# A change to a kernel

A Trainium2 kernel in raw Bass for eight cores. Each change is traced through the code before it is run; then its result is given, and at the end why.

## The inputs

From the reference program:

~~~python
kernel_name = 'mk_dlrm_tower_d1_rec_r8_3e640b'
~~~

The reference program's inputs, by name, type and shape, before any split over the cores:

~~~text
dense_ctx: float32 [2048, 16]
ids: int32 [2048, 32]
tbl_0: float32 [1250, 64]
tbl_1: float32 [1250, 64]
tbl_2: float32 [1000, 64]
tbl_3: float32 [12500, 64]
tbl_4: float32 [125000, 64]
tbl_5: float32 [1250, 64]
tbl_6: float32 [1000, 64]
tbl_7: float32 [1250, 64]
tbl_8: float32 [1250, 64]
tbl_9: float32 [125000, 64]
tbl_10: float32 [1000, 64]
tbl_11: float32 [12500, 64]
tbl_12: float32 [1000, 64]
tbl_13: float32 [1000, 64]
tbl_14: float32 [125000, 64]
tbl_15: float32 [1000, 64]
tbl_16: float32 [1000, 64]
tbl_17: float32 [12500, 64]
tbl_18: float32 [1250, 64]
tbl_19: float32 [1000, 64]
tbl_20: float32 [12500, 64]
tbl_21: float32 [1000, 64]
tbl_22: float32 [1250, 64]
tbl_23: float32 [1000, 64]
tbl_24: float32 [1000, 64]
tbl_25: float32 [1000, 64]
tbl_26: float32 [1250, 64]
tbl_27: float32 [1250, 64]
tbl_28: float32 [12500, 64]
tbl_29: float32 [12500, 64]
tbl_30: float32 [1000, 64]
tbl_31: float32 [1000, 64]
W_top1: float32 [512, 512]
b_top1: float32 [512]
W_top2: float32 [512, 256]
b_top2: float32 [256]
W_top3: float32 [256, 1]
L0_rec_kernel: float32 [64, 496, 64]
~~~

## The kernel

This version passes the check below.

~~~python
from contextlib import ExitStack
import numpy as np
import concourse.bass as bass
from concourse import mybir
F32 = mybir.dt.float32
I32 = mybir.dt.int32
U32 = mybir.dt.uint32
ALU = mybir.AluOpType
ACT = mybir.ActivationFunctionType
CORES = 8
BATCH, FIELDS, DIM, DENSE = 2048, 32, 64, 16
H1, H2 = 512, 256
N = BATCH // CORES
SUBS = N // 128
PAIRS = FIELDS * (FIELDS - 1) // 2
PHASES = FIELDS // 2
Z_BLOCKS = (PAIRS + DENSE) // 128
H1_BLOCKS, H2_BLOCKS = H1 // 128, H2 // 128
T_SLOTS = 3
PROD_SLOTS = 8
Z_BANK_PHASES = (1, 3, 5)
LOOKUP_FIELDS = {0: (2, 6), 2: (10, 12), 4: (13, 15), 6: (16, 19)}
LOOKUP_PHASES = list(LOOKUP_FIELDS)
LOOKUP_CHUNKS = 8
ORDER = [f for f in range(FIELDS) if all(f not in pair for pair in LOOKUP_FIELDS.values())]
for phase, pair in LOOKUP_FIELDS.items():
    ORDER[2 * phase:2 * phase] = pair
def pair_row(r, c):
    r, c = sorted((ORDER[r], ORDER[c]))
    return r * (FIELDS - 1) - r * (r - 1) // 2 + c - r - 1
def units_in_order():
    units = []
    for m in range(1, PHASES):
        left = list(range(m))
        if len(units) % 2:
            units.append((m, left.pop(min(1, m - 1))))
        if len(left) % 2:
            left = left[1:] + left[:1] if left[0] == 0 else left
        units += [(m, k) for k in left]
    return units
UNITS = units_in_order()
TAILS = PHASES // 2
K_COLS = len(UNITS) * 2 * DIM
def unit_col(m, k):
    return (m * (m - 1) // 2 + k) * 2 * DIM
def tail_col(t):
    return K_COLS + t * DIM
def plan():
    items = [(b[0], (a, b), None) for a, b in zip(UNITS[::2], UNITS[1::2])]
    half = max(i for i, item in enumerate(items) if item[0] <= PHASES // 2 - 1) + 1
    items.insert(half, (PHASES // 2 - 1, None, 0))
    items.append((PHASES - 1, None, 1))
    z_rows = [None] * (Z_BLOCKS * 128)
    for i, (_, units, group) in enumerate(items):
        bank, place = divmod(i // 2, 16)
        for q in range(4):
            row = 128 * (2 * bank + i % 2) + 32 * q + 2 * place
            if units is None:
                t = 4 * group + q
                z_rows[row] = pair_row(4 * t, 4 * t + 1)
                z_rows[row + 1] = pair_row(4 * t + 2, 4 * t + 3)
            else:
                m, k = units[q % 2]
                c = 2 * m + q // 2
                z_rows[row] = pair_row(2 * k, c)
                z_rows[row + 1] = pair_row(2 * k + 1, c)
    for j in range(2):
        for q in range(4):
            for e in range(2):
                z_rows[128 * (2 + j) + 32 * q + 30 + e] = PAIRS + 8 * j + 2 * q + e
    assert sorted(z_rows) == list(range(PAIRS + DENSE))
    return items, z_rows
HALVES = (slice(0, 64), slice(64, 128))
ITEM_LIST, Z_ROWS = plan()
ITEMS = len(ITEM_LIST)
FIRST_ITEM = [min(i for i, x in enumerate(ITEM_LIST) if x[0] >= m) for m in range(PHASES)]
POOL_ITEMS = [50, 54, 58]
def one_hots_before(item):
    chunks = [(n, j) for n in (2, 3) for j in range(LOOKUP_CHUNKS)]
    return chunks[4:][2 * item - 2:2 * item] if item else chunks[:4]
def transposed_before(p):
    return max(0, FIRST_ITEM[p] - (0 if p < 5 else 1 if p < 8 else 2))
def transpose_before(item):
    return [p for p in range(1, PHASES) if transposed_before(p) == item]
def gather_after(p, field):
    last = transposed_before(p) - 8
    return last if field else (last + transposed_before(p - 1) - 8) // 2
def by_vector(i):
    return i + 1 - sum(j <= i for j in POOL_ITEMS)
def wait_multiplied(engine, i, vector_sem, pool_sem):
    if i in POOL_ITEMS:
        engine.wait_ge(pool_sem, POOL_ITEMS.index(i) + 1)
    else:
        engine.wait_ge(vector_sem, by_vector(i))
def dlrm_tower(nc, ids, lookup_ids, lookup_rows, tables, lookup_tables, k_phases, k_tails, w1, b1, w2, b2, w3, dense,
               sel_in, ident_in, y_out):
    ctx = ExitStack()
    with ctx:
        def sb(name, shape, dt=F32):
            return ctx.enter_context(nc.sbuf_tensor(name, shape, dt))
        def psum(name, shape):
            return ctx.enter_context(nc.psum_tensor(name, shape, F32))
        def sem(name):
            return ctx.enter_context(nc.semaphore(name))
        k_sb = sb("k_sb", [128, K_COLS + TAILS * DIM])
        idx = sb("idx", [128, PHASES * 2 * SUBS], I32)
        wanted = sb("wanted", [128, len(LOOKUP_PHASES), 2, N], I32)
        row_of = sb("row_of", [128, LOOKUP_CHUNKS])
        stage = sb("stage", [128, PHASES, SUBS, 2, DIM])
        looked_in = sb("looked_in", [128, len(LOOKUP_PHASES), 2, LOOKUP_CHUNKS, DIM])
        e_t = sb("e_t", [128, PHASES, N])
        e_tail = sb("e_tail", [128, TAILS, N])
        prod = sb("prod", [128, PROD_SLOTS // 2, 4, 2, N])
        one_hot = [prod[:, 2 * n:2 * n + 2].rearrange("p a q j n -> p (a q j) n").rearrange(
            "p (c f) n -> p c f n", f=2) for n in range(2)]
        one_hot += [k_sb[:, unit_col(m, 0):unit_col(m, 0) + LOOKUP_CHUNKS * 2 * N].rearrange(
            "p (c f n) -> p c f n", c=LOOKUP_CHUNKS, f=2) for m in (13, 10)]
        t_sb = sb("t_sb", [128, 4, N])
        w1_sb = sb("w1_sb", [128, Z_BLOCKS, H1])
        w2_sb = sb("w2_sb", [128, H1_BLOCKS, H2])
        w3_sb = sb("w3_sb", [128, H2_BLOCKS])
        b1_sb = sb("b1_sb", [128, H1_BLOCKS])
        b2_sb = sb("b2_sb", [128, H2_BLOCKS])
        z_sb = sb("z_sb", [128, Z_BLOCKS, N])
        dense_sb = sb("dense_sb", [128, 2, N])
        h1_sb = sb("h1_sb", [128, H1_BLOCKS, N])
        h2_sb = sb("h2_sb", [128, H2_BLOCKS, N])
        y_sb = sb("y_sb", [1, N])
        sel = sb("sel", [128, 62])
        ident = sb("ident", [128, 128])
        t_ps = psum("t_ps", [128, T_SLOTS, 4, N])
        z_ps = psum("z_ps", [128, 2, N])
        e_ps = psum("e_ps", [128, 2, N])
        ident_loaded = sem("ident_loaded")
        sel_loaded = sem("sel_loaded")
        idx_loaded = sem("idx_loaded")
        rows_loaded = sem("rows_loaded")
        wanted_loaded = [sem(f"wanted_loaded{p}") for p in LOOKUP_PHASES]
        lookups_loaded = [sem(f"lookups_loaded{p}") for p in LOOKUP_PHASES]
        one_hot_ready = sem("one_hot_ready")
        k_loaded = [sem(f"k_loaded{m}") for m in range(PHASES)]
        dense_zeroed = sem("dense_zeroed")
        dense_loaded = sem("dense_loaded")
        mlp_weights_loaded = sem("mlp_weights_loaded")
        gathered = [sem(f"gathered{p}") for p in range(PHASES)]
        transposed = sem("transposed")
        e_t_ready = sem("e_t_ready")
        e_tail_ready = sem("e_tail_ready")
        items_formed = sem("items_formed")
        items_multiplied = sem("items_multiplied")
        items_copied = sem("items_copied")
        pool_multiplied = sem("pool_multiplied")
        items_summed = sem("items_summed")
        z_stored = sem("z_stored")
        h1_formed = sem("h1_formed")
        h1_stored = sem("h1_stored")
        h2_formed = sem("h2_formed")
        h2_stored = sem("h2_stored")
        y_formed = sem("y_formed")
        y_stored = sem("y_stored")
        y_written = sem("y_written")
        def e_out(p):
            return (z_ps if p in Z_BANK_PHASES else e_ps)[:, 0, :]
        def h1_out(n):
            return t_ps[:, 2, n, :]
        def prod_slot(i):
            return prod[:, i // 2 % (PROD_SLOTS // 2), :, i % 2, :]
        def by_pairs(chunks):
            return chunks.rearrange("p (a b) n -> p a b n", b=2)
        def rows_of(i):
            _, units, group = ITEM_LIST[i]
            if units is None:
                return by_pairs(e_tail[:, 4 * group:4 * group + 4, :])
            first, second = units[0][1], units[1][1]
            return e_t[:, first:second + 1:second - first, :].unsqueeze(1).to_broadcast([128, 2, 2, N])
        block = ctx.enter_context(nc.Block())
        @block.gpsimd
        def _(pool):
            nc.gpsimd.memset(dense_sb[:], 0.0).then_inc(dense_zeroed, 1)
            pool.wait_ge(idx_loaded, 16)
            for p in range(PHASES):
                if p in LOOKUP_PHASES:
                    continue
                for field in range(2):
                    if p >= 8:
                        pool.wait_ge(items_formed, gather_after(p, field))
                    elif p >= 5:
                        pool.wait_ge(e_t_ready, p - 3 + field)
                    for sub in range(SUBS):
                        column = (p * 2 + field) * SUBS + sub
                        pool.indirect_dma_start(
                            stage[:, p, sub, field, :], None, tables[2 * p + field],
                            bass.IndirectOffsetOnAxis(
                                ap=idx[:, column:column + 1].bitcast(U32), axis=0),
                        ).then_inc(gathered[p], 16)
            for n, i in enumerate(POOL_ITEMS):
                pool.wait_ge(items_summed, i // 2 * 2 - PROD_SLOTS + 2)
                pool.wait_ge(items_copied, n + 1)
                nc.gpsimd.tensor_tensor(
                    by_pairs(prod_slot(i)), by_pairs(t_sb[:]), rows_of(i), ALU.mult
                ).then_inc(pool_multiplied, 1)
        @block.sync
        def _(sp):
            def load_k(m):
                sp.dma_start(k_sb[:, unit_col(m, 0):unit_col(m, m)], k_phases[m]
                             ).then_inc(k_loaded[m], 16)
            def load_lookup(n):
                sp.dma_start(wanted[:, n], lookup_ids[:, n]).then_inc(wanted_loaded[n], 16)
                sp.dma_start(looked_in[:, n], lookup_tables[n]).then_inc(lookups_loaded[n], 16)
            sp.dma_start(idx[:], ids).then_inc(idx_loaded, 16)
            sp.dma_start(row_of[:], lookup_rows).then_inc(rows_loaded, 16)
            load_lookup(0)
            sp.wait_ge(lookups_loaded[0], 16)
            sp.dma_start(ident[:], ident_in).then_inc(ident_loaded, 16)
            load_lookup(1)
            load_k(1)
            sp.wait_ge(lookups_loaded[1], 16)
            load_k(2)
            load_k(3)
            load_lookup(2)
            load_k(4)
            sp.dma_start(sel[:], sel_in).then_inc(sel_loaded, 16)
            sp.wait_ge(lookups_loaded[2], 16)
            load_lookup(3)
            for m in range(5, 7):
                load_k(m)
            sp.wait_ge(dense_zeroed, 1)
            for q in range(4):
                sp.dma_start(dense_sb[32 * q + 30:32 * q + 32], dense[q]).then_inc(dense_loaded, 16)
            for m in range(7, PHASES):
                sp.wait_ge(e_t_ready, m - 3)
                load_k(m)
                if m == 7:
                    sp.dma_start(k_sb[:, K_COLS:], k_tails).then_inc(k_loaded[0], 16)
            for to, source in ((w1_sb, w1), (w2_sb, w2), (w3_sb, w3), (b1_sb, b1), (b2_sb, b2)):
                sp.dma_start(to[:], source).then_inc(mlp_weights_loaded, 16)
        @block.tensor
        def _(pe):
            def transpose_phase(p):
                before = p - 2 if p in Z_BANK_PHASES else p - 1 if p - 1 not in Z_BANK_PHASES else p - 2
                if before >= 0:
                    pe.wait_ge(e_tail_ready, before + 1)
                if p in LOOKUP_PHASES:
                    look_up(p)
                    return
                pe.wait_ge(gathered[p], 2 * SUBS * 16)
                for sub in range(SUBS):
                    last = nc.tensor.transpose(e_out(p)[:, sub * 128:(sub + 1) * 128],
                                               stage[:, p, sub].rearrange("p f d -> p (f d)"), ident[:])
                last.then_inc(transposed, 1)
            def look_up(p):
                n = LOOKUP_PHASES.index(p)
                pe.wait_ge(lookups_loaded[n], 16)
                for j in range(LOOKUP_CHUNKS):
                    pe.wait_ge(one_hot_ready, n * LOOKUP_CHUNKS + j + 1)
                    for field, here in enumerate(HALVES):
                        last = nc.tensor.matmul(e_out(p)[here], looked_in[:, n, field, j],
                                                one_hot[n][:, j, field],
                                                start=j == 0, stop=j == LOOKUP_CHUNKS - 1)
                last.then_inc(transposed, 1)
            def form(i):
                phase, units, group = ITEM_LIST[i]
                slot = i % T_SLOTS
                pe.wait_ge(e_t_ready, phase + 1)
                if i >= T_SLOTS:
                    wait_multiplied(pe, i - T_SLOTS, items_multiplied, items_copied)
                if units is None:
                    pe.wait_ge(k_loaded[0], 16)
                    for q in range(4):
                        t = 4 * group + q
                        col = tail_col(t)
                        for odd, here in enumerate(HALVES):
                            rows, m = HALVES[1 - odd], 2 * t + odd
                            last = nc.tensor.matmul(t_ps[here, slot, q, :], k_sb[rows, col:col + DIM],
                                                    e_t[rows, m, :], start=q % 2 == 0, stop=q % 2 == 1)
                else:
                    for m in sorted({m for m, _ in units}):
                        pe.wait_ge(k_loaded[m], 16)
                    for b, (m, k) in enumerate(units):
                        col = unit_col(m, k)
                        for a, rows in enumerate(HALVES):
                            last = nc.tensor.matmul(t_ps[:, slot, 2 * a + b, :],
                                                    k_sb[rows, col:col + 2 * DIM], e_t[rows, m, :],
                                                    start=b == 0, stop=b == 1)
                last.then_inc(items_formed, 1)
            def sum_two(i):
                if i == 0:
                    pe.wait_ge(sel_loaded, 16)
                    pe.wait_ge(e_tail_ready, Z_BANK_PHASES[-1] + 1)
                if i == 32:
                    pe.wait_ge(z_stored, 2)
                bank, place = divmod(i // 2, 16)
                selector = sel[:, 30 - 2 * place:62 - 2 * place]
                two = prod[:, i // 2 % (PROD_SLOTS // 2)]
                for j in range(2):
                    wait_multiplied(pe, i + j, items_multiplied, pool_multiplied)
                for q in range(4):
                    last = nc.tensor.matmul(z_ps[32 * q:32 * q + 32], selector, two[:, q],
                                            start=place == 0, stop=place == 15 or i == ITEMS - 2)
                last.then_inc(items_summed, 2)
            def h1_step(n, b, starts):
                return nc.tensor.matmul(h1_out(n), w1_sb[:, b, n * 128:(n + 1) * 128], z_sb[:, b, :],
                                        start=starts and b == 0 and n % 2 == 0,
                                        stop=b == Z_BLOCKS - 1 and n % 2 == 1)
            def h1_first_half(banks):
                for n in banks:
                    for b in range(Z_BLOCKS // 2):
                        h1_step(n, b, True)
            def mlp_end():
                for b in range(Z_BLOCKS // 2, Z_BLOCKS):
                    pe.wait_ge(z_stored, b + 1)
                    for n in range(H1_BLOCKS):
                        last = h1_step(n, b, False)
                        if b == Z_BLOCKS - 1 and n % 2:
                            last.then_inc(h1_formed, 2)
                for b in range(H1_BLOCKS):
                    pe.wait_ge(h1_stored, b + 1)
                    for j in range(H2_BLOCKS):
                        last = nc.tensor.matmul(t_ps[:, 0, 2 * j, :], w2_sb[:, b, j * 128:(j + 1) * 128],
                                                h1_sb[:, b, :], start=b == 0, stop=b == H1_BLOCKS - 1)
                        if b == H1_BLOCKS - 1:
                            last.then_inc(h2_formed, 1)
                for j in range(H2_BLOCKS):
                    pe.wait_ge(h2_stored, j + 1)
                    last = nc.tensor.matmul(t_ps[0:1, 1, 0, :], w3_sb[:, j:j + 1], h2_sb[:, j, :],
                                            start=j == 0, stop=j == H2_BLOCKS - 1)
                last.then_inc(y_formed, 1)
            look_up(0)
            pe.wait_ge(ident_loaded, 16)
            for i in range(ITEMS):
                for p in transpose_before(i):
                    transpose_phase(p)
                form(i)
                if i % 4 == 3 and i > 3:
                    sum_two(i - 7)
                    sum_two(i - 5)
            sum_two(ITEMS - 6)
            sum_two(ITEMS - 4)
            pe.wait_ge(mlp_weights_loaded, 5 * 16)
            pe.wait_ge(items_multiplied, by_vector(ITEMS - 3))
            h1_first_half((0, 1))
            sum_two(ITEMS - 2)
            h1_first_half((2, 3))
            mlp_end()
        @block.vector
        def _(dve):
            def multiply(i):
                if i >= PROD_SLOTS:
                    dve.wait_ge(items_summed, i // 2 * 2 - PROD_SLOTS + 2)
                if ITEM_LIST[i][1] is None:
                    dve.wait_ge(e_tail_ready, ITEM_LIST[i][0] + 1)
                else:
                    dve.wait_ge(e_t_ready, ITEM_LIST[i][0] + 1)
                dve.wait_ge(items_formed, i + 1)
                nc.vector.tensor_tensor(
                    by_pairs(prod_slot(i)), by_pairs(t_ps[:, i % T_SLOTS]), rows_of(i), ALU.mult
                ).then_inc(items_multiplied, 1)
            def one_hot_chunk(n, j):
                for field in range(2):
                    last = nc.vector.tensor_scalar(one_hot[n][:, j, field], wanted[:, n, field],
                                                   row_of[:, j:j + 1], None, ALU.is_equal)
                last.then_inc(one_hot_ready, 1)
            dve.wait_ge(rows_loaded, 16)
            for n in range(2):
                dve.wait_ge(wanted_loaded[n], 16)
                for j in range(LOOKUP_CHUNKS):
                    one_hot_chunk(n, j)
            for i in range(ITEMS):
                for n, j in one_hots_before(i):
                    if j == 0:
                        dve.wait_ge(wanted_loaded[n], 16)
                    one_hot_chunk(n, j)
                if i not in POOL_ITEMS:
                    multiply(i)
            dve.wait_ge(dense_loaded, 4 * 16)
            dve.wait_ge(items_summed, ITEMS)
            for j in range(2):
                nc.vector.tensor_tensor(z_sb[:, 2 + j, :], z_ps[:, j, :], dense_sb[:, j, :], ALU.add
                                        ).then_inc(z_stored, 1)
        @block.scalar
        def _(act):
            def copy_phase(p):
                act.wait_ge(transposed, p + 1)
                nc.scalar.copy(e_t[:, p, :], e_out(p)).then_inc(e_t_ready, 1)
                here = HALVES[p % 2]
                nc.scalar.copy(e_tail[here, p // 2, :], e_out(p)[here]).then_inc(e_tail_ready, 1)
            def copy_item(i):
                n = POOL_ITEMS.index(i)
                act.wait_ge(items_formed, i + 1)
                if n > 0:
                    act.wait_ge(pool_multiplied, n)
                nc.scalar.copy(t_sb[:], t_ps[:, i % T_SLOTS]).then_inc(items_copied, 1)
            def store_first_bank():
                act.wait_ge(items_summed, 32)
                for j in range(2):
                    nc.scalar.copy(z_sb[:, j, :], z_ps[:, j]).then_inc(z_stored, 1)
            def relu(to, source, bias):
                return nc.scalar.activation(to, source, ACT.Relu, bias=bias)
            act.wait_ge(rows_loaded, 16)
            nc.scalar.copy(y_sb[:, 0:1], row_of[0:1, 0:1])
            copy_phase(0)
            for i in range(ITEMS):
                for p in transpose_before(i):
                    copy_phase(p)
                if i in POOL_ITEMS:
                    copy_item(i)
                if i == 36:
                    store_first_bank()
            for n in range(H1_BLOCKS):
                act.wait_ge(h1_formed, n + 1)
                relu(h1_sb[:, n, :], h1_out(n), b1_sb[:, n:n + 1]
                     ).then_inc(h1_stored, 1)
            for j in range(H2_BLOCKS):
                act.wait_ge(h2_formed, j + 1)
                relu(h2_sb[:, j, :], t_ps[:, 0, 2 * j, :], b2_sb[:, j:j + 1]).then_inc(h2_stored, 1)
            act.wait_ge(y_formed, 1)
            nc.scalar.copy(y_sb[:], t_ps[0:1, 1, 0, :]).then_inc(y_stored, 1)
            act.wait_ge(y_stored, 1)
            act.dma_start(y_out, y_sb[:]).then_inc(y_written, 16)
            act.wait_ge(y_written, 16)
def kernel(**inputs):
    from concourse.bass_utils import run_bass_kernel_spmd
    nc = bass.Bass("TRN2", target_bir_lowering=False)
    repeated, per_core = {}, {}
    def declare(name, shape, dtype):
        return nc.dram_tensor(name, shape, mybir.dt.from_np(dtype), kind="ExternalInput").ap()
    def give(name, array):
        repeated[name] = np.ascontiguousarray(array)
        return declare(name, array.shape, array.dtype)
    def give_split(name, array):
        per_core[name] = np.ascontiguousarray(array)
        return declare(name, array.shape[1:], array.dtype)
    ordered = np.asarray(inputs["ids"])[:, ORDER]
    ids = ordered.reshape(CORES, SUBS, 128, FIELDS)
    ids = give_split("ids_in", ids.transpose(0, 2, 3, 1).reshape(CORES, 128, FIELDS * SUBS))
    wanted = ordered[:, [2 * p + field for p in LOOKUP_PHASES for field in range(2)]]
    wanted = wanted.reshape(CORES, 1, N, len(LOOKUP_PHASES), 2).transpose(0, 1, 3, 4, 2)
    wanted = give_split("lookup_ids_in", np.repeat(wanted, 128, axis=1))
    rows = np.arange(128 * LOOKUP_CHUNKS, dtype=np.float32).reshape(128, LOOKUP_CHUNKS)
    rows = give("lookup_rows_in", rows)
    dense = np.asarray(inputs["dense_ctx"]).reshape(CORES, N, 2, 4, 2)
    dense = give_split("dense_in", dense.transpose(0, 3, 4, 2, 1))
    looked_up = [f for pair in LOOKUP_FIELDS.values() for f in pair]
    tables = [None if f in looked_up else give(f"table_{f}", np.asarray(inputs[f"tbl_{f}"])) for f in ORDER]
    lookup_tables = []
    for p, pair in LOOKUP_FIELDS.items():
        both = np.zeros((128, 2, LOOKUP_CHUNKS, DIM), np.float32)
        for field, f in enumerate(pair):
            table = np.asarray(inputs[f"tbl_{f}"]).reshape(-1, LOOKUP_CHUNKS, DIM)
            both[:len(table), field] = table
        lookup_tables.append(give(f"lookup_table_{p}", both))
    k = np.asarray(inputs["L0_rec_kernel"])
    def weights(r, c):
        pair = k[:, pair_row(r, c), :]
        return pair if ORDER[r] < ORDER[c] else pair.T
    k_phases = [None]
    for m in range(1, PHASES):
        halves = [np.concatenate([weights(r, c) for r in range(2 * m)], axis=1) for c in (2 * m, 2 * m + 1)]
        k_phases.append(give(f"k{m}_in", np.concatenate(halves)))
    k_tails = give("k_tails_in", np.concatenate(
        [np.concatenate([weights(4 * t + 3, 4 * t + 2) for t in range(TAILS)], axis=1),
         np.concatenate([weights(4 * t, 4 * t + 1) for t in range(TAILS)], axis=1)]))
    w1 = give("w1_in", np.asarray(inputs["W_top1"])[Z_ROWS].reshape(Z_BLOCKS, 128, H1).transpose(1, 0, 2))
    b1 = give("b1_in", np.asarray(inputs["b_top1"]).reshape(H1_BLOCKS, 128).T)
    w2 = give("w2_in", np.asarray(inputs["W_top2"]).reshape(H1_BLOCKS, 128, H2).transpose(1, 0, 2))
    b2 = give("b2_in", np.asarray(inputs["b_top2"]).reshape(H2_BLOCKS, 128).T)
    w3 = give("w3_in", np.asarray(inputs["W_top3"]).reshape(H2_BLOCKS, 128).T)
    sel = np.zeros((128, 62), np.float32)
    sel[0:64, 30] = 1.0
    sel[64:128, 31] = 1.0
    sel = give("sel_in", sel)
    ident = give("ident_in", np.eye(128, dtype=np.float32))
    y = nc.dram_tensor("y_out", (1, N), F32, kind="ExternalOutput").ap()
    dlrm_tower(nc, ids, wanted, rows, tables, lookup_tables, k_phases, k_tails, w1, b1, w2, b2, w3, dense, sel, ident, y)
    in_maps = [{**repeated, **{name: a[core] for name, a in per_core.items()}} for core in range(CORES)]
    result = run_bass_kernel_spmd(nc, in_maps, core_ids=list(range(CORES)))
    return np.concatenate([result.results[core]["y_out"].reshape(N, 1) for core in range(CORES)])
~~~

## The check

Each version is built for the chip and then run in the instruction-level simulator with its race detector on. The run must end, and the outputs must be finite and agree with the reference within bounds. A version can fail by a data race, a semaphore race, a deadlock, NaN or inf, wrong values, a read of memory that it has not written, or a refusal by the build. The simulator fills memory that was never written with NaN and refuses most reads of bytes that still belong to an earlier tile. The race detector takes semaphore waits and drains, with what follows from them, as order. Queue order serves between TensorE's matmuls and transposes, except in the row-tile case below; on another engine it does not order a compute instruction's write after an earlier compute instruction's read, whatever the distance. It also counts as data races, when nothing orders them, two engines on one PSUM bank and 32-partition quadrant, reads included; two matmuls from different row tiles of one tiling mode into one bank and quadrant; and two Pool instructions in which different Q7 cores both read or both write the same 16 partitions, the cores being counted from each operand's start partition. A wait on an engine's compute instruction covers its earlier compute instructions. Most reads of SBUF or PSUM bytes last written under another tensor's name are refused, padding included.

## Change 1, to the kernel above

~~~diff
--- before.py
+++ after.py
@@ -3,6 +3,7 @@
 import concourse.bass as bass
 from concourse import mybir
 F32 = mybir.dt.float32
+F32R = mybir.dt.float32r
 I32 = mybir.dt.int32
 U32 = mybir.dt.uint32
 ALU = mybir.AluOpType
@@ -21,7 +22,9 @@
 Z_BANK_PHASES = (1, 3, 5)
 LOOKUP_FIELDS = {0: (2, 6), 2: (10, 12), 4: (13, 15), 6: (16, 19)}
 LOOKUP_PHASES = list(LOOKUP_FIELDS)
-LOOKUP_CHUNKS = 8
+ROWS = 8
+LOOKED_UP_BEFORE = {0: 0, 2: 0, 4: 2, 6: 5}
+ROUND_AFTER = {1: 1, 3: 2, 5: 3}
 ORDER = [f for f in range(FIELDS) if all(f not in pair for pair in LOOKUP_FIELDS.values())]
 for phase, pair in LOOKUP_FIELDS.items():
     ORDER[2 * phase:2 * phase] = pair
@@ -75,9 +78,6 @@
 ITEMS = len(ITEM_LIST)
 FIRST_ITEM = [min(i for i, x in enumerate(ITEM_LIST) if x[0] >= m) for m in range(PHASES)]
 POOL_ITEMS = [50, 54, 58]
-def one_hots_before(item):
-    chunks = [(n, j) for n in (2, 3) for j in range(LOOKUP_CHUNKS)]
-    return chunks[4:][2 * item - 2:2 * item] if item else chunks[:4]
 def transposed_before(p):
     return max(0, FIRST_ITEM[p] - (0 if p < 5 else 1 if p < 8 else 2))
 def transpose_before(item):
@@ -85,6 +85,9 @@
 def gather_after(p, field):
     last = transposed_before(p) - 8
     return last if field else (last + transposed_before(p - 1) - 8) // 2
+LOOKUP_END = LOOKUP_PHASES[-1] + 1
+JOBS = [job for i in range(ITEMS)
+        for job in [(p, field) for p in LOOKUP_PHASES if LOOKED_UP_BEFORE[p] == i for field in range(2)] + [i]]
 def by_vector(i):
     return i + 1 - sum(j <= i for j in POOL_ITEMS)
 def wait_multiplied(engine, i, vector_sem, pool_sem):
@@ -92,7 +95,7 @@
         engine.wait_ge(pool_sem, POOL_ITEMS.index(i) + 1)
     else:
         engine.wait_ge(vector_sem, by_vector(i))
-def dlrm_tower(nc, ids, lookup_ids, lookup_rows, tables, lookup_tables, k_phases, k_tails, w1, b1, w2, b2, w3, dense,
+def dlrm_tower(nc, ids, lookup_ids, spread_in, counts_in, tables, lookup_tables, k_phases, k_tails, w1, b1, w2, b2, w3, dense,
                sel_in, ident_in, y_out):
     ctx = ExitStack()
     with ctx:
@@ -102,20 +105,27 @@
             return ctx.enter_context(nc.psum_tensor(name, shape, F32))
         def sem(name):
             return ctx.enter_context(nc.semaphore(name))
+        def over(shapes):
+            with ExitStack() as row:
+                return [row.enter_context(nc.sbuf_tensor(name, shape, F32R)) for name, shape in shapes]
         k_sb = sb("k_sb", [128, K_COLS + TAILS * DIM])
         idx = sb("idx", [128, PHASES * 2 * SUBS], I32)
-        wanted = sb("wanted", [128, len(LOOKUP_PHASES), 2, N], I32)
-        row_of = sb("row_of", [128, LOOKUP_CHUNKS])
+        wanted = sb("wanted", [len(LOOKUP_PHASES), 2 * N], I32)
+        wanted_at = sb("wanted_at", [len(LOOKUP_PHASES), 2 * N], I32)
+        wanted_f = sb("wanted_f", [len(LOOKUP_PHASES), 2 * N])
+        spread = sb("spread", [len(LOOKUP_PHASES), len(LOOKUP_PHASES), 128])
+        counts = sb("counts", [128, 1 + ROWS])
+        one_hot = sb("one_hot", [128, len(LOOKUP_PHASES), 2, N], F32R)
+        row_in = sb("row_in", [128, LOOKUP_END * 2 * SUBS], I32)
+        picks = sb("picks", [128, LOOKUP_END * 2 * SUBS, ROWS], I32)
         stage = sb("stage", [128, PHASES, SUBS, 2, DIM])
-        looked_in = sb("looked_in", [128, len(LOOKUP_PHASES), 2, LOOKUP_CHUNKS, DIM])
+        lower, = over([("lower", [128, len(LOOKUP_PHASES), 2, ROWS * DIM])])
+        looked_in = sb("looked_in", [128, len(LOOKUP_PHASES), 2, ROWS * DIM])
         e_t = sb("e_t", [128, PHASES, N])
         e_tail = sb("e_tail", [128, TAILS, N])
         prod = sb("prod", [128, PROD_SLOTS // 2, 4, 2, N])
-        one_hot = [prod[:, 2 * n:2 * n + 2].rearrange("p a q j n -> p (a q j) n").rearrange(
-            "p (c f) n -> p c f n", f=2) for n in range(2)]
-        one_hot += [k_sb[:, unit_col(m, 0):unit_col(m, 0) + LOOKUP_CHUNKS * 2 * N].rearrange(
-            "p (c f n) -> p c f n", c=LOOKUP_CHUNKS, f=2) for m in (13, 10)]
         t_sb = sb("t_sb", [128, 4, N])
+        upper_first, = over([("upper_first", [128, 2, 2, ROWS * DIM])])
         w1_sb = sb("w1_sb", [128, Z_BLOCKS, H1])
         w2_sb = sb("w2_sb", [128, H1_BLOCKS, H2])
         w3_sb = sb("w3_sb", [128, H2_BLOCKS])
@@ -126,6 +136,8 @@
         h1_sb = sb("h1_sb", [128, H1_BLOCKS, N])
         h2_sb = sb("h2_sb", [128, H2_BLOCKS, N])
         y_sb = sb("y_sb", [1, N])
+        upper_last = sb("upper_last", [128, 2, 2, ROWS * DIM], F32R)
+        upper = [upper_first[:, 0], upper_first[:, 1], upper_last[:, 0], upper_last[:, 1]]
         sel = sb("sel", [128, 62])
         ident = sb("ident", [128, 128])
         t_ps = psum("t_ps", [128, T_SLOTS, 4, N])
@@ -134,10 +146,17 @@
         ident_loaded = sem("ident_loaded")
         sel_loaded = sem("sel_loaded")
         idx_loaded = sem("idx_loaded")
-        rows_loaded = sem("rows_loaded")
-        wanted_loaded = [sem(f"wanted_loaded{p}") for p in LOOKUP_PHASES]
+        counts_loaded = sem("counts_loaded")
+        wanted_loaded = sem("wanted_loaded")
+        spread_loaded = sem("spread_loaded")
         lookups_loaded = [sem(f"lookups_loaded{p}") for p in LOOKUP_PHASES]
+        upper_rounded = sem("upper_rounded")
+        lower_formed = sem("lower_formed")
+        wanted_ready = sem("wanted_ready")
+        wanted_spread = sem("wanted_spread")
         one_hot_ready = sem("one_hot_ready")
+        looked_up = sem("looked_up")
+        picked = sem("picked")
         k_loaded = [sem(f"k_loaded{m}") for m in range(PHASES)]
         dense_zeroed = sem("dense_zeroed")
         dense_loaded = sem("dense_loaded")
@@ -161,8 +180,16 @@
         y_written = sem("y_written")
         def e_out(p):
             return (z_ps if p in Z_BANK_PHASES else e_ps)[:, 0, :]
+        def slot_of(job):
+            return JOBS.index(job) % T_SLOTS
+        def spread_out(n):
+            return t_ps[:, 1 + n // 2, n % 2 * 2:n % 2 * 2 + 2, :]
         def h1_out(n):
-            return t_ps[:, 2, n, :]
+            return t_ps[:, slot_of(ITEMS - 3), n, :]
+        def h2_out(j):
+            return t_ps[:, slot_of(ITEMS - 2), 2 * j, :]
+        def y_out_ps():
+            return t_ps[0:1, slot_of(ITEMS - 1), 0, :]
         def prod_slot(i):
             return prod[:, i // 2 % (PROD_SLOTS // 2), :, i % 2, :]
         def by_pairs(chunks):
@@ -205,10 +232,11 @@
                 sp.dma_start(k_sb[:, unit_col(m, 0):unit_col(m, m)], k_phases[m]
                              ).then_inc(k_loaded[m], 16)
             def load_lookup(n):
-                sp.dma_start(wanted[:, n], lookup_ids[:, n]).then_inc(wanted_loaded[n], 16)
                 sp.dma_start(looked_in[:, n], lookup_tables[n]).then_inc(lookups_loaded[n], 16)
             sp.dma_start(idx[:], ids).then_inc(idx_loaded, 16)
-            sp.dma_start(row_of[:], lookup_rows).then_inc(rows_loaded, 16)
+            sp.dma_start(wanted[:], lookup_ids).then_inc(wanted_loaded, 16)
+            sp.dma_start(spread[:], spread_in).then_inc(spread_loaded, 16)
+            sp.dma_start(counts[:], counts_in).then_inc(counts_loaded, 16)
             load_lookup(0)
             sp.wait_ge(lookups_loaded[0], 16)
             sp.dma_start(ident[:], ident_in).then_inc(ident_loaded, 16)
@@ -241,29 +269,46 @@
                 if before >= 0:
                     pe.wait_ge(e_tail_ready, before + 1)
                 if p in LOOKUP_PHASES:
-                    look_up(p)
-                    return
-                pe.wait_ge(gathered[p], 2 * SUBS * 16)
+                    pe.wait_ge(picked, 2 * LOOKUP_PHASES.index(p) + 2)
+                else:
+                    pe.wait_ge(gathered[p], 2 * SUBS * 16)
                 for sub in range(SUBS):
                     last = nc.tensor.transpose(e_out(p)[:, sub * 128:(sub + 1) * 128],
                                                stage[:, p, sub].rearrange("p f d -> p (f d)"), ident[:])
                 last.then_inc(transposed, 1)
-            def look_up(p):
+            def spread_ids():
+                pe.wait_ge(spread_loaded, 16)
+                pe.wait_ge(wanted_ready, 1)
+                for n in range(len(LOOKUP_PHASES)):
+                    nc.tensor.matmul(spread_out(n), spread[:, n], wanted_f[:], start=True, stop=True
+                                     ).then_inc(wanted_spread, 1)
+            def wait_slot(job):
+                at = JOBS.index(job)
+                if at < T_SLOTS:
+                    pe.wait_ge(one_hot_ready, len(LOOKUP_PHASES))
+                elif isinstance(JOBS[at - T_SLOTS], tuple):
+                    p, field = JOBS[at - T_SLOTS]
+                    pe.wait_ge(picked, 2 * LOOKUP_PHASES.index(p) + field + 1)
+                else:
+                    wait_multiplied(pe, JOBS[at - T_SLOTS], items_multiplied, items_copied)
+            def look_up(p, field):
                 n = LOOKUP_PHASES.index(p)
-                pe.wait_ge(lookups_loaded[n], 16)
-                for j in range(LOOKUP_CHUNKS):
-                    pe.wait_ge(one_hot_ready, n * LOOKUP_CHUNKS + j + 1)
-                    for field, here in enumerate(HALVES):
-                        last = nc.tensor.matmul(e_out(p)[here], looked_in[:, n, field, j],
-                                                one_hot[n][:, j, field],
-                                                start=j == 0, stop=j == LOOKUP_CHUNKS - 1)
-                last.then_inc(transposed, 1)
+                wait_slot((p, field))
+                slot = slot_of((p, field))
+                out = [t_ps[:, slot, 2 * sub:2 * sub + 2] for sub in range(SUBS)]
+                rows = [one_hot[:, n, field, sub * 128:(sub + 1) * 128] for sub in range(SUBS)]
+                pe.wait_ge(upper_rounded, 2 * n + field + 1)
+                for sub in range(SUBS):
+                    nc.tensor.matmul(out[sub], rows[sub], upper[n][:, field], start=True, stop=False)
+                pe.wait_ge(lower_formed, 2 * n + field + 1)
+                for sub in range(SUBS):
+                    last = nc.tensor.matmul(out[sub], rows[sub], lower[:, n, field], start=False, stop=True)
+                last.then_inc(looked_up, 1)
             def form(i):
                 phase, units, group = ITEM_LIST[i]
-                slot = i % T_SLOTS
+                slot = slot_of(i)
                 pe.wait_ge(e_t_ready, phase + 1)
-                if i >= T_SLOTS:
-                    wait_multiplied(pe, i - T_SLOTS, items_multiplied, items_copied)
+                wait_slot(i)
                 if units is None:
                     pe.wait_ge(k_loaded[0], 16)
                     for q in range(4):
@@ -316,20 +361,30 @@
                 for b in range(H1_BLOCKS):
                     pe.wait_ge(h1_stored, b + 1)
                     for j in range(H2_BLOCKS):
-                        last = nc.tensor.matmul(t_ps[:, 0, 2 * j, :], w2_sb[:, b, j * 128:(j + 1) * 128],
+                        last = nc.tensor.matmul(h2_out(j), w2_sb[:, b, j * 128:(j + 1) * 128],
                                                 h1_sb[:, b, :], start=b == 0, stop=b == H1_BLOCKS - 1)
                         if b == H1_BLOCKS - 1:
                             last.then_inc(h2_formed, 1)
                 for j in range(H2_BLOCKS):
                     pe.wait_ge(h2_stored, j + 1)
-                    last = nc.tensor.matmul(t_ps[0:1, 1, 0, :], w3_sb[:, j:j + 1], h2_sb[:, j, :],
+                    last = nc.tensor.matmul(y_out_ps(), w3_sb[:, j:j + 1], h2_sb[:, j, :],
                                             start=j == 0, stop=j == H2_BLOCKS - 1)
                 last.then_inc(y_formed, 1)
-            look_up(0)
-            pe.wait_ge(ident_loaded, 16)
+            spread_ids()
             for i in range(ITEMS):
+                for p in LOOKUP_PHASES:
+                    if LOOKED_UP_BEFORE[p] == i and p != 2:
+                        look_up(p, 0)
+                        look_up(p, 1)
+                if i == 0:
+                    pe.wait_ge(ident_loaded, 16)
+                    transpose_phase(0)
+                    transpose_phase(1)
+                    look_up(2, 0)
+                    look_up(2, 1)
                 for p in transpose_before(i):
-                    transpose_phase(p)
+                    if p > 1:
+                        transpose_phase(p)
                 form(i)
                 if i % 4 == 3 and i > 3:
                     sum_two(i - 7)
@@ -353,23 +408,43 @@
                     dve.wait_ge(e_t_ready, ITEM_LIST[i][0] + 1)
                 dve.wait_ge(items_formed, i + 1)
                 nc.vector.tensor_tensor(
-                    by_pairs(prod_slot(i)), by_pairs(t_ps[:, i % T_SLOTS]), rows_of(i), ALU.mult
+                    by_pairs(prod_slot(i)), by_pairs(t_ps[:, slot_of(i)]), rows_of(i), ALU.mult
                 ).then_inc(items_multiplied, 1)
-            def one_hot_chunk(n, j):
+            def form_lower(n):
                 for field in range(2):
-                    last = nc.vector.tensor_scalar(one_hot[n][:, j, field], wanted[:, n, field],
-                                                   row_of[:, j:j + 1], None, ALU.is_equal)
-                last.then_inc(one_hot_ready, 1)
-            dve.wait_ge(rows_loaded, 16)
-            for n in range(2):
-                dve.wait_ge(wanted_loaded[n], 16)
-                for j in range(LOOKUP_CHUNKS):
-                    one_hot_chunk(n, j)
+                    dve.wait_ge(upper_rounded, 2 * n + field + 1)
+                    nc.vector.tensor_tensor(lower[:, n, field], looked_in[:, n, field], upper[n][:, field],
+                                            ALU.subtract).then_inc(lower_formed, 1)
+            def pick(p, field):
+                n = LOOKUP_PHASES.index(p)
+                dve.wait_ge(looked_up, 2 * n + field + 1)
+                column = (2 * p + field) * SUBS
+                shape = [128, SUBS, DIM]
+                rows = t_ps[:, slot_of((p, field))].rearrange("p (s a) (b d) -> p s (a b) d", s=SUBS, d=DIM)
+                for row in range(ROWS):
+                    last = nc.vector.copy_predicated(
+                        stage[:, p, :, field, :],
+                        picks[:, column:column + SUBS, row:row + 1].to_broadcast(shape), rows[:, :, row])
+                last.then_inc(picked, 1)
+            dve.wait_ge(wanted_loaded, 16)
+            nc.vector.tensor_scalar(wanted_at[:], wanted[:], 3, None, ALU.arith_shift_right)
+            nc.vector.tensor_copy(wanted_f[:], wanted_at[:]).then_inc(wanted_ready, 1)
+            dve.wait_ge(idx_loaded, 16)
+            dve.wait_ge(counts_loaded, 16)
+            nc.vector.tensor_scalar(row_in[:], idx[:, 0:LOOKUP_END * 2 * SUBS], ROWS - 1, None, ALU.bitwise_and)
+            shape = [128, LOOKUP_END * 2 * SUBS, ROWS]
+            nc.vector.tensor_tensor(picks[:], row_in[:].unsqueeze(2).to_broadcast(shape),
+                                    counts[:, 1:].unsqueeze(1).to_broadcast(shape), ALU.is_equal)
+            for n in range(len(LOOKUP_PHASES)):
+                dve.wait_ge(wanted_spread, n + 1)
+                nc.vector.tensor_scalar(one_hot[:, n], spread_out(n), counts[:, 0:1], None, ALU.is_equal
+                                        ).then_inc(one_hot_ready, 1)
             for i in range(ITEMS):
-                for n, j in one_hots_before(i):
-                    if j == 0:
-                        dve.wait_ge(wanted_loaded[n], 16)
-                    one_hot_chunk(n, j)
+                for p in LOOKUP_PHASES:
+                    if LOOKED_UP_BEFORE[p] == i:
+                        form_lower(LOOKUP_PHASES.index(p))
+                        pick(p, 0)
+                        pick(p, 1)
                 if i not in POOL_ITEMS:
                     multiply(i)
             dve.wait_ge(dense_loaded, 4 * 16)
@@ -389,19 +464,26 @@
                 act.wait_ge(items_formed, i + 1)
                 if n > 0:
                     act.wait_ge(pool_multiplied, n)
-                nc.scalar.copy(t_sb[:], t_ps[:, i % T_SLOTS]).then_inc(items_copied, 1)
+                nc.scalar.copy(t_sb[:], t_ps[:, slot_of(i)]).then_inc(items_copied, 1)
             def store_first_bank():
                 act.wait_ge(items_summed, 32)
                 for j in range(2):
                     nc.scalar.copy(z_sb[:, j, :], z_ps[:, j]).then_inc(z_stored, 1)
+            def round_upper(n):
+                act.wait_ge(lookups_loaded[n], 16)
+                for field in range(2):
+                    nc.scalar.copy(upper[n][:, field], looked_in[:, n, field]).then_inc(upper_rounded, 1)
             def relu(to, source, bias):
                 return nc.scalar.activation(to, source, ACT.Relu, bias=bias)
-            act.wait_ge(rows_loaded, 16)
-            nc.scalar.copy(y_sb[:, 0:1], row_of[0:1, 0:1])
+            act.wait_ge(counts_loaded, 16)
+            nc.scalar.copy(y_sb[:, 0:1], counts[0:1, 0:1])
+            round_upper(0)
             copy_phase(0)
             for i in range(ITEMS):
                 for p in transpose_before(i):
                     copy_phase(p)
+                    if p in ROUND_AFTER:
+                        round_upper(ROUND_AFTER[p])
                 if i in POOL_ITEMS:
                     copy_item(i)
                 if i == 36:
@@ -412,9 +494,9 @@
                      ).then_inc(h1_stored, 1)
             for j in range(H2_BLOCKS):
                 act.wait_ge(h2_formed, j + 1)
-                relu(h2_sb[:, j, :], t_ps[:, 0, 2 * j, :], b2_sb[:, j:j + 1]).then_inc(h2_stored, 1)
+                relu(h2_sb[:, j, :], h2_out(j), b2_sb[:, j:j + 1]).then_inc(h2_stored, 1)
             act.wait_ge(y_formed, 1)
-            nc.scalar.copy(y_sb[:], t_ps[0:1, 1, 0, :]).then_inc(y_stored, 1)
+            nc.scalar.copy(y_sb[:], y_out_ps()).then_inc(y_stored, 1)
             act.wait_ge(y_stored, 1)
             act.dma_start(y_out, y_sb[:]).then_inc(y_written, 16)
             act.wait_ge(y_written, 16)
@@ -434,19 +516,23 @@
     ids = ordered.reshape(CORES, SUBS, 128, FIELDS)
     ids = give_split("ids_in", ids.transpose(0, 2, 3, 1).reshape(CORES, 128, FIELDS * SUBS))
     wanted = ordered[:, [2 * p + field for p in LOOKUP_PHASES for field in range(2)]]
-    wanted = wanted.reshape(CORES, 1, N, len(LOOKUP_PHASES), 2).transpose(0, 1, 3, 4, 2)
-    wanted = give_split("lookup_ids_in", np.repeat(wanted, 128, axis=1))
-    rows = np.arange(128 * LOOKUP_CHUNKS, dtype=np.float32).reshape(128, LOOKUP_CHUNKS)
-    rows = give("lookup_rows_in", rows)
+    wanted = give_split("lookup_ids_in", wanted.reshape(CORES, N, len(LOOKUP_PHASES), 2).transpose(
+        0, 2, 3, 1).reshape(CORES, len(LOOKUP_PHASES), 2 * N))
+    spread = np.repeat(np.eye(len(LOOKUP_PHASES), dtype=np.float32)[:, :, None], 128, axis=2)
+    spread = give("spread_in", spread)
+    counts = np.zeros((128, 1 + ROWS), np.float32)
+    counts[:, 0] = np.arange(128)
+    counts[:, 1:] = np.arange(ROWS)
+    counts = give("counts_in", counts)
     dense = np.asarray(inputs["dense_ctx"]).reshape(CORES, N, 2, 4, 2)
     dense = give_split("dense_in", dense.transpose(0, 3, 4, 2, 1))
     looked_up = [f for pair in LOOKUP_FIELDS.values() for f in pair]
     tables = [None if f in looked_up else give(f"table_{f}", np.asarray(inputs[f"tbl_{f}"])) for f in ORDER]
     lookup_tables = []
     for p, pair in LOOKUP_FIELDS.items():
-        both = np.zeros((128, 2, LOOKUP_CHUNKS, DIM), np.float32)
+        both = np.zeros((128, 2, ROWS * DIM), np.float32)
         for field, f in enumerate(pair):
-            table = np.asarray(inputs[f"tbl_{f}"]).reshape(-1, LOOKUP_CHUNKS, DIM)
+            table = np.asarray(inputs[f"tbl_{f}"]).reshape(-1, ROWS * DIM)
             both[:len(table), field] = table
         lookup_tables.append(give(f"lookup_table_{p}", both))
     k = np.asarray(inputs["L0_rec_kernel"])
@@ -471,7 +557,7 @@
     sel = give("sel_in", sel)
     ident = give("ident_in", np.eye(128, dtype=np.float32))
     y = nc.dram_tensor("y_out", (1, N), F32, kind="ExternalOutput").ap()
-    dlrm_tower(nc, ids, wanted, rows, tables, lookup_tables, k_phases, k_tails, w1, b1, w2, b2, w3, dense, sel, ident, y)
+    dlrm_tower(nc, ids, wanted, spread, counts, tables, lookup_tables, k_phases, k_tails, w1, b1, w2, b2, w3, dense, sel, ident, y)
     in_maps = [{**repeated, **{name: a[core] for name, a in per_core.items()}} for core in range(CORES)]
     result = run_bass_kernel_spmd(nc, in_maps, core_ids=list(range(CORES)))
     return np.concatenate([result.results[core]["y_out"].reshape(N, 1) for core in range(CORES)])
~~~

### Trace

1. The hunks in order.
   - Constants: `F32R`, `ROWS = 8`, `LOOKED_UP_BEFORE`, `ROUND_AFTER`. `one_hots_before` goes; `JOBS` joins lookups and items in one slot order.
   - SBUF: new `wanted`, `wanted_at`, `wanted_f`, `spread`, `counts`, `one_hot`, `row_in`, `picks`, `upper_last`. `lower` overlays `looked_in`; `upper_first` overlays `w1_sb`.
   - Semaphores: eight new ones, from `counts_loaded` to `picked`; `rows_loaded` and the per-phase `wanted_loaded` go.
   - Slots: `slot_of`, `spread_out`, `h1_out`, `h2_out`, `y_out_ps` in `t_ps`.
   - SP: loads for ids, spread and counts.
   - PE: `spread_ids`, `wait_slot`, a new `look_up`, and transposes for lookup phases.
   - DVE: `form_lower`, `pick` and an integer prologue. ACT: `round_upper`. Host: new layouts.

2. Space. `k_sb` is 15872 × 4 = 63488 B and `idx` 256. The three wanted buffers and `spread` take 8192, `counts` 36, `one_hot` 8192, `row_in` 112, `picks` 896. `stage`, `looked_in` and `e_t` take 49152, `e_tail` 8192, `prod` 32768, `t_sb` 4096. `w1_sb` takes 8192, `w2_sb` 4096, `w3_sb` and biases 32, `z_sb` 4096, `dense_sb` 2048, `h1_sb` 4096, `h2_sb` 2048, `y_sb` 1024. `upper_last` takes 8192, `sel` 248, `ident` 512. The sum is 209964 B, below about 212,800 by about 2,800 B, enough for small alignment gaps.

3. Overlays. Could `looked_in` be read after `lower` has replaced it? `lower` and `looked_in` are both 16384 B at one start. ACT reads `looked_in[:, n, field]` and increments `upper_rounded`; DVE waits `2 * n + field + 1` before writing `lower[:, n, field]` from the same elements. No later read of those elements uses the `looked_in` name, so this closes. `upper_first` is 8192 B, exactly `w1_sb`. The w1 DMA follows `sp.wait_ge(e_t_ready, 12)`, and phase 2's transpose needs `picked` 4, which follows the lookup matmuls and both subtractions on `upper_first`.

4. Slots. `JOBS` begins (0,0), (0,1), (2,0), (2,1), 0, 1, (4,0), (4,1), 2. PE issues them in that order. Jobs 0 to 2 wait `one_hot_ready` 4, after every DVE read of `spread_out`. Job 3 reuses slot 0 and waits `picked` 1; item 0 at place 4 reuses slot 1 and waits `picked` 2. Middle: (6,0) precedes item 5, with `one_hot` complete. Last: there are 62 items and 70 jobs, so items 59, 60 and 61 have slots 1, 2 and 0. `h1_out` uses slot 1 after item 59 is multiplied; h2 and y use 2 and 0 after `sum_two(60)` has waited for both products. No slot is entered early.

5. PSUM banks. A slot is 4 × 256 × 4 = 4096 B, two banks. A spread result is 512 fp32 in its own bank, and DVE waits `wanted_spread` n+1 before reading bank 2+n. A lookup's `out[sub]` is one bank with its own start and stop, so neither group's start clears the other's bits.

6. Does the order deadlock? Item 0 has phase 2, item 1 phase 3, item 3 phase 4. PE runs `look_up(0,*)`, transposes 0 and 1, then `look_up(2,*)`. ACT runs `round_upper(0)`, `copy_phase(0)`, `copy_phase(1)`, `round_upper(1)`, which matches. `round_upper(2)` follows phase 3, transposed before item 1, while `look_up(4,*)` comes before item 2. `round_upper(3)` follows phase 5, transposed before item 4, while `look_up(6,*)` comes before item 5. No cycle shows.

7. Values and operands. Host tables are `reshape(-1, ROWS * DIM)`, so id>>3 is the table row and id&7 the 64-wide piece. In `rows`, a steps 256 and b steps 64 with four of them, so `(a b)` has one step. Exactly one of eight predicates holds per id, so `stage` is fully written before the transpose. Upper and lower parts restore nearly the full fp32 value. The matmuls use F32R on both sides, each operand written as F32R by ACT or DVE. `copy_predicated` has its data in PSUM and its mask in SBUF, from partition 0.

8. The DVE prologue needs its own neighbours checked. The lines are `nc.vector.tensor_scalar(wanted_at[:], wanted[:], 3, ...)` and then `nc.vector.tensor_copy(wanted_f[:], wanted_at[:]).then_inc(wanted_ready, 1)`. The first writes 512 int32 words in four partitions; the second reads those same bytes. What orders the read after the write? The first has no `then_inc`, no wait stands between them, and no drain is printed. `wanted_ready` is raised only by the reader, so it orders PE's read of `wanted_f`, not this pair. The Trainium skill's VectorE page says that the per-instruction pipeline flush does not make a same-engine read-after-write safe, and reports a stale tail of a just-written tile. The pair stays unordered.

9. The same shape appears again: `tensor_scalar(row_in[:], ...)` without an increment, then `tensor_tensor(picks[:], row_in[:]...)`. The two DMA waits precede both. A second unordered read-after-write stands there. `picks` itself is safe before `pick`: the `one_hot_ready` increments come after its write, PE waits 4, and DVE waits `looked_up`.

10. In `pick`, eight `copy_predicated` instructions write one `stage` region back to back, with an increment only on the last. Their predicates are disjoint at run time, but their access patterns are equal. This is a further possible write-after-write report, weaker than steps 8 and 9. PE's read is covered by `picked`.

11. Weighing. Slots, overlays, bank use, progress and arithmetic close. The unordered `wanted_at` read comes first, on every schedule and on all cores, with `row_in` next and the `stage` writes after. The forecast is that the race detector reports the adjacent DVE pair; the doubt left is whether it accepts queue order for a read after a write on that engine.

Verdict before the run: it fails with a data race (chance of passing: 20 in 100).

### Result

The version failed with a data race.

~~~text
RaceCondition: Single-core race (core 0)
READ(wanted_at) without proper synchronization with prior op WRITE(wanted_at) which is DVE instruction #1, but this READ is only synchronized with DVE instructions through #0.
Prior Instruction I-1028 : DVE TensorScalarPtr out=[dt.int32@wanted_at_set:[[512, 4], [1, 512]]] in=[dt.int32@wanted_set:[[512, 4], [1, 512]], 3] op0=AluOpType.arith_shift_right reverse0=False op1=AluOpType.bypass reverse1=False apply_transpose=False is_tensor_scalar_addr=False is_scalar_tensor_tensor=False is_tensor_tensor_scan=False negate_second_output=False 
Current Instruction I-1029 : DVE TensorCopy out=[dt.float32@wanted_f_set:[[512, 4], [1, 512]]] in=[dt.int32@wanted_at_set:[[512, 4], [1, 512]]]  update:S[wanted_ready]++1
~~~

## Trying a fix

Step 8: `I-1029` reads `wanted_at` straight after `I-1028`, DVE #1, writes it, synchronized only through #0. Step 9's `row_in` pair and step 10's eight writes of `stage` have the same missing order. Each pair needs a counted increment and a DVE wait.

~~~diff
--- before.py
+++ after.py
@@ -158,4 +158,6 @@
         looked_up = sem("looked_up")
         picked = sem("picked")
+        wanted_shifted = sem("wanted_shifted")
+        row_in_ready = sem("row_in_ready")
         k_loaded = [sem(f"k_loaded{m}") for m in range(PHASES)]
         dense_zeroed = sem("dense_zeroed")
@@ -270,5 +272,5 @@
                     pe.wait_ge(e_tail_ready, before + 1)
                 if p in LOOKUP_PHASES:
-                    pe.wait_ge(picked, 2 * LOOKUP_PHASES.index(p) + 2)
+                    pe.wait_ge(picked, ROWS * (2 * LOOKUP_PHASES.index(p) + 2))
                 else:
                     pe.wait_ge(gathered[p], 2 * SUBS * 16)
@@ -289,5 +291,5 @@
                 elif isinstance(JOBS[at - T_SLOTS], tuple):
                     p, field = JOBS[at - T_SLOTS]
-                    pe.wait_ge(picked, 2 * LOOKUP_PHASES.index(p) + field + 1)
+                    pe.wait_ge(picked, ROWS * (2 * LOOKUP_PHASES.index(p) + field + 1))
                 else:
                     wait_multiplied(pe, JOBS[at - T_SLOTS], items_multiplied, items_copied)
@@ -423,14 +425,20 @@
                 rows = t_ps[:, slot_of((p, field))].rearrange("p (s a) (b d) -> p s (a b) d", s=SUBS, d=DIM)
                 for row in range(ROWS):
-                    last = nc.vector.copy_predicated(
+                    if row:
+                        dve.wait_ge(picked, ROWS * (2 * n + field) + row)
+                    nc.vector.copy_predicated(
                         stage[:, p, :, field, :],
-                        picks[:, column:column + SUBS, row:row + 1].to_broadcast(shape), rows[:, :, row])
-                last.then_inc(picked, 1)
+                        picks[:, column:column + SUBS, row:row + 1].to_broadcast(shape), rows[:, :, row]
+                    ).then_inc(picked, 1)
             dve.wait_ge(wanted_loaded, 16)
-            nc.vector.tensor_scalar(wanted_at[:], wanted[:], 3, None, ALU.arith_shift_right)
+            nc.vector.tensor_scalar(wanted_at[:], wanted[:], 3, None, ALU.arith_shift_right
+                                    ).then_inc(wanted_shifted, 1)
+            dve.wait_ge(wanted_shifted, 1)
             nc.vector.tensor_copy(wanted_f[:], wanted_at[:]).then_inc(wanted_ready, 1)
             dve.wait_ge(idx_loaded, 16)
             dve.wait_ge(counts_loaded, 16)
-            nc.vector.tensor_scalar(row_in[:], idx[:, 0:LOOKUP_END * 2 * SUBS], ROWS - 1, None, ALU.bitwise_and)
+            nc.vector.tensor_scalar(row_in[:], idx[:, 0:LOOKUP_END * 2 * SUBS], ROWS - 1, None, ALU.bitwise_and
+                                    ).then_inc(row_in_ready, 1)
+            dve.wait_ge(row_in_ready, 1)
             shape = [128, LOOKUP_END * 2 * SUBS, ROWS]
             nc.vector.tensor_tensor(picks[:], row_in[:].unsqueeze(2).to_broadcast(shape),
~~~

Both prologue reads now wait for their writers, and within a lookup each predicated copy waits for the one before it. `picked` rises by eight per lookup, to 64 in all; both PE waits are scaled by `ROWS`, so they still name the last copy of a lookup. The new waits depend only on earlier DVE work, so they bring no cycle, and no SBUF is added. The doubt left is a hidden fault in the predicated copies or the F32R values. Chance of passing: 77 in 100.

The patched version passed the check.

The pass confirms that the ordered version is race-free in the check; it was not run on a chip. The patch cures the two prologue reads. "Each pair needs" is proven for `wanted_at` alone: no run tested the `row_in` wait or the waits between the `stage` copies by itself, and the latter may be more order than needed. The latter add seven waits in each of the eight `pick` calls; the rest of the change stays.

## Why change 1 failed

In the check, a VectorE read of bytes that an earlier VectorE instruction wrote needs a semaphore wait or a drain between the two; queue order is not enough. The message names the missing order, and the Trainium skill's VectorE page also says that the pipeline flush does not supply it. Before the change DVE compared DMA-loaded ids and row numbers behind DMA waits, and PE read the results behind `one_hot_ready`, so the prologue had no such pair.

A chip is open to harm too. The page reports that a copy of the tail of a tile just written read about its last 32 bf16 columns stale. Stale ids would select wrong table rows. How much of this int32 pair would be stale is not run.

The trace in hindsight. The forecast was right, and step 8 decided it. Two counts are wrong. Step 1 says "eight new ones": with the single `wanted_loaded` that replaces the per-phase list, nine are created. Step 3 says "both subtractions on `upper_first`": there are four, two fields for each of two lookups, all before `picked` 4.

The result settles the doubt of step 11: queue order is not enough for a DVE read after a DVE write. The second pair of step 9 and the repeated `stage` writes of step 10 are not reached by the failing run. The patched version orders all of them at once, so its pass does not show whether the `stage` writes would have been reported. It also bears out steps 3 to 7 on overlays, slots, banks, progress and values as far as the check goes.

To carry over. When a change adds a short chain of VectorE instructions, check each read of a buffer that an earlier one wrote for an order between them: a wait before the reader on an increment of the writer, or of a VectorE instruction between the two, directly or through another engine that waited for it, or a drain. An increment on the reader orders only what comes later.
